# A change to a kernel

A Trainium2 kernel in Tile. Each change is traced through the code before it is run; then its result is given, and at the end why.

## The inputs

From the reference program:

~~~python
kernel_name = 'mk_gnn_preln_d1_gnn_r8_bad59f'
def setup_inputs(seed: int=0):
    np.random.seed(seed)
    _w = jnp.asarray
    def _rec_inputs():
        import jax
        import jax.numpy as jnp
        _gk = jax.random.key(seed)
        x = -0.0003713 + 1 * jax.random.normal(jax.random.fold_in(_gk, 1), (12500, 256), jnp.float32)
        src = jax.random.randint(jax.random.fold_in(_gk, 2), (200000,), 0, 12500, jnp.int32)
        dst = jnp.minimum((12500 * jax.random.uniform(jax.random.fold_in(_gk, 3), (200000,)) ** 2.0).astype(jnp.int32), 99999)
        _o = jnp.argsort(dst, stable=True)
        src = src[_o]
        dst = dst[_o]
        return (x, src, dst)
    x, src, dst = _rec_inputs()
    def _L0_gnn_setup():
        import jax, jax.numpy as jnp
        import numpy as np
        N, HID, HEADS = (6250, 256, 8)
        D = HID // HEADS
        E = 100000
        def _gnn_layer(x, edge_index, Wq, bq, Wk, bk, Wv, bv, Wskip, bskip, gamma, beta):
            n = x.shape[0]
            src, dst = (edge_index[0], edge_index[1])
            q = (x @ Wq + bq).reshape(n, HEADS, D)
            k = (x @ Wk + bk).reshape(n, HEADS, D)
            v = (x @ Wv + bv).reshape(n, HEADS, D)
            logits = jnp.einsum('ehd,ehd->eh', q[dst], k[src]) / jnp.sqrt(jnp.float32(D))
            seg_max = jax.ops.segment_max(logits, dst, num_segments=n)
            expv = jnp.exp(logits - seg_max[dst])
            denom = jax.ops.segment_sum(expv, dst, num_segments=n)
            attn = expv / denom[dst]
            agg = jax.ops.segment_sum(attn[:, :, None] * v[src], dst, num_segments=n)
            out = agg.reshape(n, HID) + (x @ Wskip + bskip)
            h = jax.nn.gelu(out, approximate=False)
            y = x + h
            mu = jnp.mean(y, axis=-1, keepdims=True)
            var = jnp.var(y, axis=-1, keepdims=True)
            return (y - mu) / jnp.sqrt(var + 1e-05) * gamma + beta
        key = jax.random.key(seed)
        ks = jax.random.split(key, 12)
        s = 0.02
        x = jax.random.normal(ks[0], (N, HID), dtype=jnp.float32)
        edge_index = jax.random.randint(ks[1], (2, E), 0, N, dtype=jnp.int64)
        Wq = jax.random.normal(ks[2], (HID, HID), dtype=jnp.float32) * s
        bq = jnp.zeros((HID,), dtype=jnp.float32)
        Wk = jax.random.normal(ks[3], (HID, HID), dtype=jnp.float32) * s
        bk = jnp.zeros((HID,), dtype=jnp.float32)
        Wv = jax.random.normal(ks[4], (HID, HID), dtype=jnp.float32) * s
        bv = jnp.zeros((HID,), dtype=jnp.float32)
        Wskip = jax.random.normal(ks[5], (HID, HID), dtype=jnp.float32) * s
        bskip = jnp.zeros((HID,), dtype=jnp.float32)
        gamma = jnp.ones((HID,), dtype=jnp.float32)
        beta = jnp.zeros((HID,), dtype=jnp.float32)
        return {'x': x, 'edge_index': edge_index, 'Wq': Wq, 'bq': bq, 'Wk': Wk, 'bk': bk, 'Wv': Wv, 'bv': bv, 'Wskip': Wskip, 'bskip': bskip, 'gamma': gamma, 'beta': beta}
    _L0_gnn_all = _L0_gnn_setup()
    _L0_gnn_in = {k: v for k, v in _L0_gnn_all.items() if k in ('Wq', 'bq', 'Wk', 'bk', 'Wv', 'bv', 'Wskip', 'bskip', 'gamma', 'beta')}
    del _L0_gnn_all
    return {'x': x, 'src': src, 'dst': dst, 'L0_gnn_Wq': _L0_gnn_in['Wq'], 'L0_gnn_bq': _L0_gnn_in['bq'], 'L0_gnn_Wk': _L0_gnn_in['Wk'], 'L0_gnn_bk': _L0_gnn_in['bk'], 'L0_gnn_Wv': _L0_gnn_in['Wv'], 'L0_gnn_bv': _L0_gnn_in['bv'], 'L0_gnn_Wskip': _L0_gnn_in['Wskip'], 'L0_gnn_bskip': _L0_gnn_in['bskip'], 'L0_gnn_gamma': _L0_gnn_in['gamma'], 'L0_gnn_beta': _L0_gnn_in['beta']}
~~~

## The kernel

This version passes the check below. Parts that the changes do not touch are left out, as marked.

~~~python
import math
from contextlib import ExitStack
import concourse.bass as bass
import concourse.tile as tile
from concourse import mybir
from concourse._compat import with_exitstack
from concourse.bass import ds
from concourse.masks import make_identity
F32 = mybir.dt.float32
BF16 = mybir.dt.bfloat16
I32 = mybir.dt.int32
AF = mybir.ActivationFunctionType
OP = mybir.AluOpType
AX = mybir.AxisListType
SP = mybir.EngineType.SP
PSUM = bass.MemoryType.PSUM
DRAM = bass.MemoryType.DRAM
P = 128
HEADS = 8
BIG = 1.0e38
OFF = 1 << 20
EPS = 1e-5
S = 8
K = 3
CH = K * P
WN = 64
NARROW = {0: 0, 2: 32, 1: 64, 3: 96}
WNN = 32
USED = {WNN: 30, WN: 60}
FIN_FIRST = 10
# ... lines 31 to 36 stand in the diff
@with_exitstack
def gnn_kernel(ctx: ExitStack, tc: tile.TileContext, x, src, dst, Wq, bq, Wk, bk, Wv, bv,
               Wskip, bskip, gamma, beta, out):
    nc = tc.nc
    N, HID = x.shape
    E = src.shape[0]
    D = HID // HEADS
    KC = HID // P
    SUMS = HEADS * (D + 1)
    KV = 2 * HID
    NBLK = N // P + 1
    NP = NBLK * P
    NB = next(n for n in (7, 6, 5, 4, 3, 2, 1) if NBLK % n == 0)
    assert HID % P == 0 and NP + P <= OFF and NBLK <= P and N > P
    dram = ctx.enter_context(tc.tile_pool(name="dram", bufs=1, space=DRAM))
    consts = ctx.enter_context(tc.tile_pool(name="consts", bufs=1))
    h_tab = dram.tile([NP + WN, HID], F32, name="h_tab")
    kv_tab = dram.tile([NP, KV], F32, name="kv_tab")
    ident = consts.tile([P, P], F32, name="ident")
    make_identity(nc, ident)
    w_s = consts.tile([P, KC, HID], F32, name="w_s")
    w_q = consts.tile([P, KC, HID], F32, name="w_q")
    one_row = consts.tile([3, P], BF16, name="one_row")
    b_q3 = consts.tile([3, 2, HID], BF16, name="b_q3")
    b_s3 = consts.tile([3, 2, HID], BF16, name="b_s3")
    nc.vector.memset(one_row, 1.0)
    gam = consts.tile([P, HID], F32, name="gam")
    b_o3 = consts.tile([3, 2, HID], BF16, name="b_o3")
    eps = consts.tile([P, 1], F32, name="eps")
    nc.vector.memset(eps, EPS)
    def weights(t, w):
        return nc.sync.dma_start(t, w.rearrange("(c p) n -> p c n", p=P))
    def rows(t, a):
        return nc.scalar.dma_start(t, bass.AP(tensor=a.tensor, offset=a.offset,
                                              ap=[[0, t.shape[0]], [1, HID]]))
    def pieces(b3, b, scale):
        with tc.tile_pool(name="pcs", bufs=1) as pool:
            left = pool.tile([3, 3, HID], F32, name="left")
            t = pool.tile([3, 3, HID], BF16, name="piece")
            own = pool.tile([3, 2], F32, name="piece_of")
            nc.gpsimd.iota(own, pattern=[[1, 2]], base=0, channel_multiplier=1,
                           allow_small_or_imprecise_dtypes=True)
            rows(left[:, 0, :], b)
            nc.vector.tensor_scalar(left[:, 0, :], left[:, 0, :], scale, None, op0=OP.mult)
            for i in range(3):
                nc.vector.tensor_copy(t[:, i, :], left[:, i, :])
                if i < 2:
                    nc.vector.tensor_tensor(left[:, i + 1, :], left[:, i, :], t[:, i, :],
                                            op=OP.subtract)
            nc.vector.tensor_scalar(own[:, 1:2], own[:, 0:1], 0.0, None, op0=OP.is_equal)
            nc.vector.tensor_scalar(left[:, 0, :], t[:, 0, :], own[:, 1:2], None, op0=OP.mult)
            for i in (1, 2):
                nc.vector.tensor_scalar(own[:, 1:2], own[:, 0:1], float(i), None,
                                        op0=OP.is_equal)
                nc.vector.scalar_tensor_tensor(left[:, 0, :], t[:, i, :], own[:, 1:2],
                                               left[:, 0, :], op0=OP.mult, op1=OP.add)
            for i in range(2):
                nc.vector.tensor_copy(b3[:, i, :], left[:, 0, :])
    def transposed(pool, psum, h):
        ps = psum.tile([P, KC, P], F32, name="ps_t")
        for c in range(KC):
            nc.tensor.transpose(ps[:, c, :], h[:, c * P:(c + 1) * P], ident)
        hT = pool.tile([P, KC, P], F32, name="hT")
        return hT, nc.scalar.copy(hT, ps)
    def norm_stats(pool, t, mean, rstd):
        n = t.shape[1]
        st = pool.tile([P, n, 6], F32, name="st")
        mv = pool.tile([P, n, 2], F32, name="mv")
        for b in range(n):
            nc.vector.bn_stats(st[:, b, :], t[:, b, :])
            nc.vector.bn_aggr(mv[:, b, :], st[:, b, :])
        nc.vector.tensor_copy(mean, mv[:, :, 0])
        nc.scalar.activation(rstd, mv[:, :, 1], AF.Sqrt, bias=eps)
        nc.vector.reciprocal(rstd, rstd)
    def project():
        last, turned, products = None, None, []
        def behind(ins, other):
            tc.add_manual_dep(ins.ins, other.ins.name, mybir.DependencyInfo(
                mybir.DependencyClass.NoSync, mybir.DependencyReason.DATA), reason="kept order")
        sizes = [1] * NBLK
# ... lines 117 to 119 left out
        with tc.tile_pool(name="proj_c", bufs=1) as cpool, \
# ... lines 121 to 138 left out
            for t, w in ((w_kv[:, :, :HID], Wk), (w_kv[:, :, HID:], Wv)):
                weights(t, w)
            x_in.append(load(starts[1], sizes[1]))
            for t, a in ((b_kv[:, :HID], bk), (b_kv[:, HID:], bv)):
                rows(t, a)
            def prepare(g):
                nonlocal last
                n = sizes[g]
                if g + 2 < len(sizes):
                    x_in.append(load(starts[g + 2], sizes[g + 2]))
# ... lines 149 to 171 left out
            for g, (b0, n) in enumerate(zip(starts, sizes)):
# ... lines 173 to 176 left out
                if g == 3:
                    for ins in [rows(gam, gamma)] + \
                            [weights(t, w) for t, w in ((w_q, Wq), (w_s, Wskip))]:
# ... lines 180 to 190 left out
                for b in range(n):
# ... lines 192 to 196 left out
                    products.append(ins)
# ... lines 198 to 204 left out
    def queries(q_tab):
        with tc.tile_pool(name="qry", bufs=2) as pool, \
                tc.tile_pool(name="qry_ps", bufs=2, space=PSUM) as psum:
            for b in range(NBLK):
# ... lines 209 to 217 left out
                nc.scalar.copy(q, ps)
                nc.sync.dma_start(q_tab[b * P:(b + 1) * P, :], q)
    def finish(pool, psum, n, xt, sums, weights, h, b_s, bet, o):
        den = pool.tile([P, n, HEADS], F32, name="den")
        nc.vector.tensor_scalar(den, weights, 1e-30, None, op0=OP.max)
# ... lines 223 to 246 left out
    NST = -(-(LEN + LEN // 128) // (CH - 1))
    KL = next(n for n in range(1, K + 1)
# ... lines 249 to 256 left out
    idx = pl.tile([P, S, K, NST], I32, name="idx")
# ... lines 258 to 331 left out
def make_plan(tc, pool, ep, psum, src, dst, N, LEN, NST, SLACK, NT, dram, ident, flag, idx, d0_row,
# ... lines 333 to 376 left out
    step = pool.tile([NST, 1], F32, name="step")
    nc.gpsimd.iota(step, pattern=[[0, 1]], base=0, channel_multiplier=STEP,
                   allow_small_or_imprecise_dtypes=True)
    at = pool.tile([NST, S], F32, name="at_f")
    nc.vector.tensor_scalar(at, begin[:, :S], step, None, op0=OP.add)
# ... lines 382 to 395 left out
    for s in range(S):
        ps = psum.tile([P, K, NST], F32, name="ps_i")
        for j in range(K):
            ins = nc.tensor.transpose(ps[:, j, :], sf[:, s, j * P:(j + 1) * P],
                                      ident[:NST, :NST])
            if j == 0:
                tc.add_manual_dep(
                    ins.ins, products[len(products) * (3 * S + s) // (6 * S)].ins.name,
                    mybir.DependencyInfo(mybir.DependencyClass.NoSync,
                                         mybir.DependencyReason.DATA), reason="kept order")
# ... lines 406 to 412 left out
    turn = pool.tile([NST, S], F32, name="turn")
    nc.vector.tensor_tensor(turn, df[:, :, CH - 1], last, op=OP.min)
    nc.vector.tensor_sub(turn, turn, d0)
# ... lines 416 to 420 left out
    line = pool.tile([1, 2, S], F32, name="line")
# ... lines 422 to 428 left out
    for i, w in enumerate((WNN, WN)):
# ... lines 430 to 504 left out
    ps = psum.tile([1, 3, P], F32, name="ps_w")
# ... lines 506 to 520 left out
    slot = pool.tile([NST, CH], F32, name="slot_n")
    nc.gpsimd.iota(slot, pattern=[[1, CH]], base=0, channel_multiplier=0,
                   allow_small_or_imprecise_dtypes=True)
# ... lines 524 to 532 left out
    for i, w in enumerate((WNN, WN)):
# ... lines 534 to 552 left out
    row(5, lambda t: nc.vector.tensor_tensor(t, dl, turn[:, :, None].to_broadcast([NST, S, CH]),
# ... lines 554 to 567 left out
    ps = psum.tile([2, P], F32, name="ps_w")
# ... lines 569 to 641 left out
def walk_streams(tc, N, HID, NST, KL, many, ident, idx, d0_row, slot_row, near, near_n, e_tab, pen_tab, h_tab,
                 kv_tab, table, x, out, w_q, w_s, one_row, b_q3, b_s3, b_o3, gam, eps):
    nc = tc.nc
    KV = kv_tab.shape[1]
# ... lines 646 to 653 left out
    def keep(ins):
        before = latest.get(ins.ins.engine)
        if before is not None:
            tc.add_manual_dep(ins.ins, before, mybir.DependencyInfo(
                mybir.DependencyClass.NoSync, mybir.DependencyReason.DATA), reason="kept order")
        latest[ins.ins.engine] = ins.ins.name
        return ins
# ... lines 661 to 664 left out
    class Pair:
# ... lines 666 to 676 left out
        def fetch(self):
# ... lines 678 to 680 left out
            for b, (node, row) in enumerate(zip(nodes, rows)):
# ... lines 682 to 689 left out
        def turn(self):
            ps = self.ps_h()
            for b in range(2):
                for c in range(KC):
                    self.keep(nc.tensor.transpose(ps[:, b, c, :], self.h[:, b, c * P:(c + 1) * P],
                                                  ident))
            self.hT = self.pool.tile([P, 2, KC, P], F32, name="hT")
            self.keep(nc.scalar.copy(self.hT, ps))
# ... lines 698 to 702 left out
        def skip(self):
            self.ps = self.ps_o()
            self.keep(nc.tensor.matmul(self.ps, one_row, b_s3, start=True, stop=False,
                                       skip_group_check=True))
            for b in range(2):
                for c in range(KC):
                    self.keep(nc.tensor.matmul(self.ps[:, b, :], self.hT[:, b, c, :], w_s[:, c, :],
                                               start=False, stop=False, skip_group_check=True))
        def add(self):
            for b in range(2):
                self.keep(nc.tensor.matmul(self.ps[:, b, :], ident, self.o[:, b, :], start=False,
                                           stop=True, skip_group_check=True))
# ... lines 715 to 725 left out
            self.rstd = self.pool.tile([P, 2], F32, name="rstd" + self.own, bufs=self.depth)
            self.keep(nc.scalar.activation(self.rstd, self.mv[:, :, 1], AF.Sqrt, bias=eps))
        def factors(self):
            self.nm = self.pool.tile([P, 2], F32, name="nm" + self.own, bufs=self.depth)
            self.keep(nc.vector.reciprocal(self.rstd, self.rstd))
            self.keep(nc.vector.scalar_tensor_tensor(self.nm, self.mv[:, :, 0], -1.0, self.rstd,
                                                     op0=OP.mult, op1=OP.mult))
        def normal(self):
            for b in range(2):
                self.keep(nc.scalar.activation(self.g[:, b, :], self.g[:, b, :], AF.Identity,
                                               scale=self.rstd[:, b:b + 1],
                                               bias=self.nm[:, b:b + 1]))
        def shifted(self):
            self.xb = hot_ps.tile([P, 2, HID], F32, name="ps_hot")
            self.keep(nc.tensor.matmul(self.xb, one_row, b_o3, start=True, stop=False,
                                       skip_group_check=True))
            for b in range(2):
                self.keep(nc.tensor.matmul(self.xb[:, b, :], ident, self.x[:, b, :], start=False,
                                           stop=True, skip_group_check=True))
        def scale(self):
            self.keep(nc.vector.tensor_mul(self.g, self.g,
                                           gam[:, None, :].to_broadcast([P, 2, HID])))
            self.keep(nc.vector.tensor_add(self.y, self.g, self.xb))
        def store(self, b):
            if b == 0 and not self.own:
                self.nodes = loaded(slot_row[0:1, self.m, 0:2], N - P)
            self.keep(nc.sync.dma_start(out[ds(self.nodes[b], P), :], self.y[:, b, :]))
    class Last(Pair):
        own, depth = "_l", 4
        def __init__(self, pool, m, room, ps_h, ps_o, keep):
            Pair.__init__(self, pool, m, ps_h, ps_o, keep)
            self.room = room
        def places(self):
            room = self.room
            self.sums = room[:, :2 * SUMS].rearrange("p (b d) -> p b d", b=2)
            self.x = room[:, 2 * SUMS:2 * SUMS + 2 * HID].rearrange("p (b d) -> p b d", b=2)
            self.h = room[:, 2 * SUMS + 2 * HID:2 * SUMS + 4 * HID].rearrange(
                "p (b d) -> p b d", b=2)
            self.o = self.g = self.sums[:, :, HEADS:]
            self.y = self.x
        def fetch_rows(self):
            self.places()
            self.nodes = loaded(slot_row[0:1, self.m, 0:2], N - P)
            for b, node in enumerate(self.nodes):
                self.keep(nc.sync.dma_start(self.x[:, b, :], x[ds(node, P), :]))
                self.keep(nc.sync.dma_start(self.h[:, b, :], h_tab[ds(node, P), :]))
        def find_sums(self):
            self.rows = loaded(slot_row[0:1, self.m, 2:4], S * NT - P)
        def fetch_sums(self):
            for b, row in enumerate(self.rows):
                self.keep(nc.sync.dma_start(self.sums[:, b, :], tab[ds(row, P), :]))
    rest = []
    with ExitStack() as es:
        def pool_of(name, bufs, **kw):
            return es.enter_context(tc.tile_pool(name=name, bufs=bufs, **kw))
        one = pool_of("wk1", 1)
        gath = pool_of("gath", 6)
        early = pool_of("early", 3)
        hold = pool_of("hold", 2)
        hot = pool_of("hot", 2)
        work = pool_of("work", 2)
        fin = pool_of("fin", 2)
        qe_ps = pool_of("qe_ps", 2, space=PSUM)
        hot_ps = pool_of("hot_ps", 2, space=PSUM)
        xt_ps = pool_of("xt_ps", 1, space=PSUM)
        ag_ps = pool_of("ag_ps", 1, space=PSUM)
        ones = one.tile([P, 1], F32, name="ones")
        nc.vector.memset(ones, 1.0)
        low0 = one.tile([SH, 1], F32, name="low0")
        nc.vector.memset(low0, -BIG)
        wden = []
        for i in range(2):
            t = one.tile([P, S, HEADS], F32, name=f"wden{i}")
            nc.vector.memset(t, 1.0)
            wden.append(t)
        def nodes(c):
            return loaded(d0_row[0:1, c * S:(c + 1) * S], N - 1)
        dummy = one.tile([1, 2], F32, name="dummy")
        nc.vector.memset(dummy, 1.0)
        def table_of(function):
# ... lines 806 to 811 stand in the diff
        def prefetch(c):
            g = step[c]
            g["et"] = early.tile([6 * S, CH], BF16, name="et")
            keep(nc.sync.dma_start(g["et"], e_tab[c]))
        def penalties(c):
            g = step[c]
            g["pen"] = early.tile([P, CH + 1], F32, name="pen", bufs=2)
            keep(nc.sync.dma_start(g["pen"], bass.AP(
                tensor=pen_tab.tensor, offset=pen_tab.offset + c * 2 * S * (CH + 1),
                ap=[[CH + 1, 2 * S], [0, HEADS], [1, CH + 1]])))
        def windows(c):
            hw = step[c]["hw"] = hold.tile([P, 3, HID], F32, name="hw")
            for s, node in enumerate(nodes(c)):
                i, at, w = where(s)
                keep(nc.sync.dma_start(hw[at:at + w, i, :], h_tab[ds(node, w), :]))
        def turn_windows(c, part):
            g = step[c]
            tiles = (range(1), range(1, 3))[part]
            ps = hot_ps.tile([P, 2, KC, P], F32, name="ps_hot")[:, :len(tiles)]
            for b, i in enumerate(tiles):
                for k in range(KC):
                    keep(nc.tensor.transpose(ps[:, b, k, :], g["hw"][:, i, k * P:(k + 1) * P],
                                             ident))
            g["hwT"] = hold.tile([P, 2, KC, P], F32, name="hwT", bufs=1)[:, :len(tiles)]
            keep(nc.scalar.copy(g["hwT"], ps))
        def queries(c, part):
            g = step[c]
            if part == 0:
                g["qw"] = hold.tile([P, 3, HID], F32, name="qw")
            tiles = (slice(0, 1), slice(1, 3))[part]
            n = tiles.stop - tiles.start
            ps = hot_ps.tile([P, 2, HID], F32, name="ps_hot")[:, :n]
            keep(nc.tensor.matmul(ps, one_row, b_q3[:, :n], start=True, stop=False,
                                  skip_group_check=True))
            for b in range(n):
                for k in range(KC):
                    keep(nc.tensor.matmul(ps[:, b, :], g["hwT"][:, b, k, :], w_q[:, k, :],
                                          start=False, stop=k == KC - 1, skip_group_check=True))
            keep(nc.scalar.copy(g["qw"][:, tiles, :], ps))
        def gather(c, j):
            t = gath.tile([P, S, KV], F32, name="kv")
            for s in range(S):
# ... lines 854 to 863 stand in the diff
            ps = hot_ps.tile([P, S * WN], F32, name="ps_hot")
            keep(nc.tensor.matmul(ps[:, :CH], near[:, i * P:(i + 1) * P], step[c]["et"],
                                  start=True, stop=True))
            keep(nc.scalar.activation(step[c]["to_e"][:, i, :], ps[:, :CH], AF.Relu, scale=-1.0,
                                      bias=ones))
        def hot_n(c, j):
            n = near_n.shape[1]
            if j == 0:
                step[c]["to_n"] = hot.tile([P, K, n], F32, name="to_n", bufs=1)
            ps = hot_ps.tile([P, S * WN], F32, name="ps_hot")[:, :n]
            keep(nc.tensor.matmul(ps, step[c]["et"][:, j * P:(j + 1) * P], near_n, start=True,
                                  stop=True))
            keep(nc.scalar.activation(step[c]["to_n"][:, j, :], ps, AF.Relu, scale=-1.0,
                                      bias=ones))
        def spread(c, j, half):
            g = step[c]
            ps = qe_ps.tile([P, 2, 2, HID], F32, name="ps_qe")
            for a in range(2):
                for b in range(2):
                    r = slice(b * WN, (b + 1) * WN)
                    keep(nc.tensor.matmul(ps[:, b, a, :],
                                          g["to_e"][r, 2 * half + a, j * P:(j + 1) * P],
                                          g["qw"][r, (half + a) * half, :], start=True, stop=True))
            g["qe", half] = ps
        def times(c, j, half):
            g = step[c]
            k = g["kv"][j][:, 4 * half:4 * half + 4, :HID].rearrange("p (a b) d -> p a b d", a=2)
            keep(nc.vector.tensor_tensor(k, g["qe", half].rearrange("p b a d -> p a b d"), k,
# ... lines 892 to 898 stand in the diff
                                             "p s (h d) -> p s h d", h=HEADS),
# ... lines 900 to 906 stand in the diff
                keep(nc.scalar.copy(g["xt"][:SH, 0:1],
                                    low0 if c == 0 else step[c - 1]["M"][:, CH - 1:]))
        def maxima(c):
            g = step[c]
            n = tiles_of(c) * P
            X, R, pen = g["xt"][:SH, :n], g["xt"][SH:, :n], g["pen"]
            M = g["M"] = work.tile([SH, CH], F32, name="M")[:, :n]
            W = g["W"] = work.tile([SH, CH], F32, name="W", bufs=1)[:, :n]
            keep(nc.vector.tensor_tensor_scan(R, pen[:SH, :n], X, -BIG, op0=OP.add, op1=OP.max))
            keep(nc.vector.tensor_tensor_scan(mirrored(M, 0, n), mirrored(pen[SH:, :], 1, n),
                                              mirrored(R, 0, n), -BIG, op0=OP.add, op1=OP.max))
            keep(nc.vector.tensor_tensor(W, X, M, op=OP.subtract))
            keep(nc.scalar.activation(W, W, AF.Exp))
        def turn_back(c):
            g = step[c]
            n = tiles_of(c)
            ps = g["xt"][:, :K * SH].rearrange("p (k n) -> p k n", k=K)
            for j in range(n):
                keep(nc.tensor.transpose(ps[:, j, :], g["W"][:, j * P:(j + 1) * P],
                                         ident[:SH, :SH]))
            g["w"] = work.tile([P, K, SH], F32, name="w", bufs=1)
            keep(nc.scalar.copy(g["w"][:, :n, :], ps[:, :n, :]))
# ... lines 929 to 938 stand in the diff
            wj = g["w"][:, j, :].rearrange("p (s h) -> p s h", s=S)
            keep(nc.vector.tensor_tensor(
                t[:, :, HEADS:].rearrange("p s (h d) -> p s h d", h=HEADS),
                wj[:, :, :, None].to_broadcast([P, S, HEADS, D]),
# ... lines 943 to 965 stand in the diff
            keep(nc.scalar.copy(g["sums"][:, i, :], ps))
            if c + 1 < NST:
                for s in streams:
                    at = where(s)[1]
                    keep(nc.scalar.copy(step[c + 1]["kv"][0][0:1, s, HID - HEADS:],
                                        ps[at:at + 1, :]))
            for s in streams:
# ... lines 973 to 978 stand in the diff
        assert all(len(ms) == 1 for c, ms in due.items() if c < NST)
        rest = due.get(NST - 1, []) + due.get(NST, [])
        extra = [m for m in rest if m >= SURE]
        rest = [m for m in rest if m < SURE]
        prefetch(0)
        penalties(0)
        windows(0)
# ... lines 986 to 992 stand in the diff
                prefetch(2)
        for i in range(S // 2):
            hot_e(0, i)
        for c in range(2):
            for part in range(2):
                turn_windows(c, part)
                queries(c, part)
# ... lines 1000 to 1012 stand in the diff
            turn(0, j)
        assert len(rest) <= 4
        lasts, banks = [], {}
        def room(i):
            if i % 2 == 0:
                room.tile = gath.tile([P, S, KV], F32, name="kv").rearrange("p s d -> p (s d)")
            half = S * KV // 2
            return room.tile[:, i % 2 * half:i % 2 * half + half]
        def bank(i):
            def get():
                if i % 2 == 0:
                    banks[i // 2] = qe_ps.tile([P, 2, 2, HID], F32, name="ps_qe")
                return banks[i // 2][:, i % 2]
            return get
        def last(i):
            if i < len(rest):
                lasts.append(Last(fin, rest[i], room(i),
                                  lambda: hot_ps.tile([P, 2, KC, P], F32, name="ps_hot"),
                                  bank(i), keep))
                lasts[i].fetch_rows()
        pair = before = None
        for c in range(NST - 1):
            pair_next = None
            if c in due:
                pair_next = Pair(fin, due[c][0],
                                 lambda: hot_ps.tile([P, 2, KC, P], F32, name="ps_hot"),
                                 lambda: ag_ps.tile([P, 2 * HID], F32, name="ps_a").rearrange(
                                     "p (b d) -> p b d", b=2),
# ... lines 1041 to 1069 stand in the diff
                before.store(0)
            if pair:
                pair.turn()
# ... lines 1073 to 1082 stand in the diff
                pair.divide()
            if pair_next:
                pair_next.fetch()
            if before:
                before.store(1)
            if c == NST - 2:
                for i in range(4):
                    last(i)
            if pair:
                pair.add()
            if c + 2 < NST:
# ... lines 1094 to 1100 stand in the diff
                queries(c + 2, 1)
# ... lines 1102 to 1122 stand in the diff
                    pair_next.skip()
            if pair:
                table_of(AF.Sqrt)
                pair.stats()
                pair.root()
                table_of(AF.Exp)
            if c == NST - 2:
                add_up(c, 2)
            before, pair = pair, pair_next
# ... lines 1132 to 1145 stand in the diff
            pair.divisors()
            pair.divide()
        if before:
# ... lines 1149 to 1155 stand in the diff
        if before:
            before.normal()
# ... lines 1158 to 1172 stand in the diff
            before.scale()
        for p in lasts:
            p.fetch_sums()
        if pair:
            pair.stats()
            pair.root()
            pair.factors()
            pair.normal()
            pair.shifted()
            pair.scale()
            table_of(AF.Gelu)
        for p in lasts[1:]:
            p.turn()
            p.skip()
        for p in (before, pair):
            if p:
                p.store(0)
                p.store(1)
        for p in lasts:
            p.divisors()
            p.divide()
            p.add()
            p.gelu()
        table_of(AF.Sqrt)
        for i in range(len(lasts) + 2):
            if i < len(lasts):
                lasts[i].stats()
                lasts[i].root()
            if 0 < i <= len(lasts):
                lasts[i - 1].factors()
                lasts[i - 1].normal()
                lasts[i - 1].shifted()
            if i > 1:
                lasts[i - 2].scale()
                lasts[i - 2].store(0)
                lasts[i - 2].store(1)
        if extra:
            with tc.If(many > 0):
                for m in extra:
                    p = Pair(fin, m, lambda: hot_ps.tile([P, 2, KC, P], F32, name="ps_hot"),
                             lambda: ag_ps.tile([P, 2 * HID], F32, name="ps_a").rearrange(
                                 "p (b d) -> p b d", b=2), lambda ins: ins)
                    for stage in (p.fetch, p.turn, p.skip, p.divisors, p.divide, p.add, p.gelu,
                                  p.stats, p.root, p.factors, p.normal, p.shifted, p.scale):
                        stage()
                    for b in range(2):
                        p.store(b)
def walk_partitions(tc, src, dst, N, NP, HID, ident, flag, q_tab, kv_tab, table, dram):
    nc = tc.nc
    E = src.shape[0]
    KV = kv_tab.shape[1]
    D = HID // HEADS
    SUMS = HID + HEADS
    ROW = SUMS + HEADS
    T = 8
    C = -(-E // (P * T)) * T
    NCHUNK = C // T
    NBLK = NP // P
    LASTROW = NP + P - 1
    SC = HEADS * (T + 1)
    sorted_d = dram.tile([P * C, 2], I32, name="sorted_d")
    walk = ExitStack()
    edge = walk.enter_context(tc.tile_pool(name="edge", bufs=1))
    dst_i = load_edges(nc, edge, dst, E, C, N, "dst_g")
    src_i = load_edges(nc, edge, src, E, C, 0, "src_g")
    with tc.tile_pool(name="zero", bufs=1) as pool:
        zero = pool.tile([P, 7, ROW], F32, name="zero_t")
        nc.vector.memset(zero, 0.0)
        for b0 in range(0, NBLK, 7):
            n = min(7, NBLK - b0)
            nc.scalar.dma_start(table[b0 * P:(b0 + n) * P, :].rearrange("(b p) d -> p b d", p=P),
                                zero[:, :n, :])
        first0 = pool.tile([P, ROW], F32, name="first0")
        nc.vector.memset(first0[:, :SUMS], 0.0)
        nc.vector.memset(first0[:, SUMS:], -BIG)
        nc.scalar.dma_start(table[NP:, :], first0)
    unsorted = nc.values_load(flag[0:1, 1:2], min_val=0, max_val=1)
    with tc.If(unsorted > 0):
        sort_edges(tc, src_i, dst_i, sorted_d, ident, NBLK)
    same = edge.tile([P, C], F32, name="same")
    slot = edge.tile([P, C], I32, name="slot")
# ... lines 1254 to 1271 left out
    for i in range(2):
        pen = edge.tile([P, SC + 1], F32, name=f"pen{i}")
        nc.vector.memset(pen, -BIG)
        PEN.append(pen)
    gath = walk.enter_context(tc.tile_pool(name="gath", bufs=3))
# ... lines 1277 to 1279 left out
    def gather(c):
        qt = gath.tile([P, T, HID], F32, name="qt")
        kvt = gath.tile([P, T, KV], F32, name="kvt")
        for j in range(T):
            t = c * T + j
            for o, tab, idx in ((qt, q_tab, dst_i), (kvt, kv_tab, src_i)):
                nc.gpsimd.indirect_dma_start(
                    out=o[:, j, :], out_offset=None, in_=tab[:, :],
                    in_offset=bass.IndirectOffsetOnAxis(ap=idx[:, t:t + 1], axis=0))
        loaded[c] = (qt, kvt)
    for c in range(min(2, NCHUNK)):
        gather(c)
    prev_m = prev_a = None
    scatters = []
    for c in range(NCHUNK):
        if c + 2 < NCHUNK:
            gather(c + 2)
        qt, kvt = loaded.pop(c)
        X = small.tile([P, HEADS, T + 1], F32, name="X")
        if c:
            nc.scalar.copy(X[:, :, 0], prev_m[:, :, T])
# ... lines 1301 to 1331 left out
        nc.scalar.copy(a4[:, :, :, D], w3)
        nc.scalar.copy(A[:, 1:, SUMS:], M[:, :, 1:].rearrange("p h t -> p t h"))
        for j in range(T):
# ... lines 1335 to 1337 left out
            if t < C - 1:
# ... lines 1339 to 1344 left out
                scatters.append(s)
        prev_m, prev_a = M, A
    with tc.tile_pool(name="mrg", bufs=1) as pool, \
# ... lines 1348 to 1357 left out
        ps = psum.tile([P, 2, P], F32, name="ps_lab")
# ... lines 1359 to 1387 left out
        step = pool.tile([P, P], F32, name="step")
        nc.gpsimd.iota(step, pattern=[[-1, P]], base=0, channel_multiplier=1,
                       allow_small_or_imprecise_dtypes=True)
        nc.vector.tensor_scalar(tri[:, 0], step, 0.0, None, op0=OP.is_gt)
        nc.vector.tensor_scalar(tri[:, 1], step, 0.0, None, op0=OP.is_ge)
        prior = pool.tile([P, 2], F32, name="prior")
        before = pool.tile([P, 2, P], F32, name="before")
# ... lines 1395 to 1398 left out
        where = pool.tile([P, 2], F32, name="where")
        nc.vector.scalar_tensor_tensor(where, prior, float(OFF), label, op0=OP.mult, op1=OP.add)
        where_i = pool.tile([P, 2], I32, name="where_i")
        nc.vector.tensor_copy(where_i, where)
# ... lines 1403 to 1414 left out
def sort_edges(tc, src_i, dst_i, sorted_d, ident, nblk):
    nc = tc.nc
    C = dst_i.shape[1]
    with tc.tile_pool(name="srt", bufs=1) as one, tc.tile_pool(name="srt2", bufs=2) as two, \
# ... lines 1419 to 1422 left out
        step = one.tile([P, P], F32, name="s_step")
        nc.gpsimd.iota(step, pattern=[[1, P]], base=0, channel_multiplier=-1,
                       allow_small_or_imprecise_dtypes=True)
        above = one.tile([P, P], F32, name="above")
        below = one.tile([P, P], F32, name="below")
        nc.vector.tensor_scalar(above, step, 0.0, None, op0=OP.is_gt)
        nc.vector.tensor_scalar(below, step, 0.0, None, op0=OP.is_lt)
# ... lines 1430 to 1456 left out
        ps_a = psum.tile([P, nblk], F32, name="ps_a")
        ps_b = psum.tile([P, nblk], F32, name="ps_b")
        nc.tensor.matmul(ps_a, above, base, start=True, stop=True)
# ... lines 1460 to 1466 left out
        with tc.For_i(0, C, 1) as i:
# ... lines 1468 to 1474 left out
            nc.scalar.copy(hlT, ps_t[:, 0, :])
# ... lines 1476 to 1484 left out
            at = two.tile([P, 1], I32, name="at")
# ... lines 1486 to 1499 left out
def kernel(**inputs):
# ... lines 1501 to 1507 left out
    for name in _INS:
        a = _np.ascontiguousarray(inputs[name])
        arrays[f"in_{name}_dram"] = a
        args.append(nc.dram_tensor(f"in_{name}_dram", a.shape, _mybir.dt.from_np(a.dtype),
                                   kind="ExternalInput").ap())
    args.append(nc.dram_tensor("out_0_dram", inputs['x'].shape, _mybir.dt.float32,
# ... lines 1514 to 1518 left out
~~~

## The check

Each version is built for the chip and then run in the instruction-level simulator with its race detector on. The run must end, and the outputs must be finite and agree with the reference within bounds. A version can fail by a data race, a semaphore race, a deadlock, NaN or inf, wrong values, a read of memory that it has not written, or a refusal by the build. The simulator fills memory that was never written with NaN and refuses most reads of bytes that still belong to an earlier tile. Tile gives a tile its slot at its first write; tiles of one tag take their slots in the order in which the code first writes them, while other ready work may be reordered; a deadlock over slots is found when the kernel is built.

## Change 1, to the kernel above

~~~diff
--- before.py
+++ after.py
@@ -31,6 +31,7 @@
 FIN_RATE = 39
 SURE = 50
 PAD = 127.0
+ORDER = (2, 0, 1)
 ROOM = 128
 NOWHERE = 96.0
 IN_RANGE = "every node's number in the tables made on the chip is clamped to the list of nodes"
@@ -806,6 +807,8 @@
             keep(nc.scalar.activation(dummy[:, 1:2], dummy[:, 0:1], function))
         def tiles_of(c):
             return KL if c == NST - 1 else K
+        def order(c):
+            return [j for j in ORDER if j < tiles_of(c)]
         step = [dict() for _ in range(NST + 3)]
         def where(s):
             return (0, NARROW[s], WNN) if s in NARROW else (s // 2 - 1, s % 2 * WN, WN)
@@ -854,10 +857,10 @@
                 nc.gpsimd.indirect_dma_start(
                     out=t[:, s, :], out_offset=None, in_=kv_tab[:, :],
                     in_offset=bass.IndirectOffsetOnAxis(ap=idx[:, s, j, c:c + 1], axis=0))
-            step[c].setdefault("kv", []).append(t)
-        def gather_next(c, j):
-            if c + 2 < NST and j < tiles_of(c + 2):
-                gather(c + 2, j)
+            step[c].setdefault("kv", {})[j] = t
+        def gather_next(c, n):
+            if c + 2 < NST and n < tiles_of(c + 2):
+                gather(c + 2, order(c + 2)[n])
         def hot_e(c, i):
             if i == 0:
                 step[c]["to_e"] = hot.tile([P, S // 2, CH], F32, name="to_e")
@@ -892,7 +895,7 @@
                                          op=OP.mult))
         def total(c, j):
             g = step[c]
-            if j == 0:
+            if j == order(c)[0]:
                 g["L"] = work.tile([P, K, SH], F32, name="L")
             keep(nc.vector.tensor_reduce(g["L"][:, j, :].rearrange("p (s h) -> p s h", s=S),
                                          g["kv"][j][:, :, :HID].rearrange(
@@ -900,7 +903,7 @@
                                          AX.X, OP.add))
         def turn(c, j):
             g = step[c]
-            if j == 0:
+            if j == order(c)[0]:
                 g["xt"] = xt_ps.tile([P, 512], F32, name="ps_x")
             keep(nc.tensor.transpose(g["xt"][:SH, j * P:(j + 1) * P], g["L"][:, j, :], ident))
             if j == 0:
@@ -929,10 +932,12 @@
         def weights(c):
             g = step[c]
             g["vw"] = [work.tile([P, S, SUMS], F32, name="vw", bufs=K) for _ in range(K)]
-            keep(nc.scalar.copy(wden[c % 2][0:1], g["kv"][0][0:1, :, HID - HEADS:HID]))
-            for j in range(1, tiles_of(c)):
-                keep(nc.scalar.copy(g["vw"][j][:, :, :HEADS],
-                                    g["w"][:, j, :].rearrange("p (s h) -> p s h", s=S)))
+            for j in order(c):
+                if j:
+                    keep(nc.scalar.copy(g["vw"][j][:, :, :HEADS],
+                                        g["w"][:, j, :].rearrange("p (s h) -> p s h", s=S)))
+        def carried(c):
+            keep(nc.scalar.copy(wden[c % 2][0:1], step[c]["kv"][0][0:1, :, HID - HEADS:HID]))
         def weigh(c, j):
             g = step[c]
             t = g["vw"][j]
@@ -943,23 +948,26 @@
                 g["kv"][j][:, :, HID:].rearrange("p s (h d) -> p s h d", h=HEADS), op=OP.mult))
             if j == 0:
                 keep(nc.vector.tensor_tensor(t[:, :, :HEADS], wj, wden[c % 2], op=OP.mult))
-        def add_up(c, i, tiles=range(K)):
+        def add_up_products(c, i, a=0, b=K):
             g = step[c]
+            tiles = order(c)
             streams = [s for s in range(S) if where(s)[0] == i]
-            if tiles[0] == 0:
+            if a == 0:
                 g["ps", i] = (hot_ps.tile([P, 2 * HID], F32, name="ps_hot")
                               if i == 1 or i == 2 and c > NST - 3 else
                               ag_ps.tile([P, 2 * HID], F32, name="ps_a"))[:, :SUMS]
             ps = g["ps", i]
-            for j in tiles:
+            for j in tiles[a:b]:
                 for s in streams:
                     _, at, w = where(s)
                     keep(nc.tensor.matmul(ps[at:at + w, :],
                                           g["to_n"][:, j, i * P + at:i * P + at + w],
-                                          g["vw"][j][:, s, :], start=j == 0,
-                                          stop=j == tiles_of(c) - 1, skip_group_check=True))
-            if tiles[-1] < tiles_of(c) - 1:
-                return
+                                          g["vw"][j][:, s, :], start=j == tiles[0],
+                                          stop=j == tiles[-1], skip_group_check=True))
+        def add_up_results(c, i):
+            g = step[c]
+            ps = g["ps", i]
+            streams = [s for s in range(S) if where(s)[0] == i]
             if i == 0:
                 g["sums"] = work.tile([P, 3, SUMS], F32, name="sums_w", bufs=1)
                 g["nodes"] = nodes(c)
@@ -973,6 +981,9 @@
                 _, at, w = where(s)
                 keep(nc.sync.dma_start(table[s, ds(g["nodes"][s], USED[w]), :],
                                        g["sums"][at + 1:at + 1 + USED[w], i, :]))
+        def add_up(c, i, a=0):
+            add_up_products(c, i, a)
+            add_up_results(c, i)
         due = {}
         for m in range(NPAIR):
             due.setdefault(min(NST, FIN_FIRST + m * FIN_RATE // 32), []).append(m)
@@ -986,7 +997,7 @@
         prefetch(1)
         penalties(1)
         for c in range(2):
-            for j in range(tiles_of(c)):
+            for j in order(c):
                 gather(c, j)
             if c == 0:
                 windows(1)
@@ -1000,13 +1011,13 @@
             if c == 0:
                 windows(2)
                 for half in range(2):
-                    spread(0, 0, half)
+                    spread(0, ORDER[0], half)
         for i in range(S // 2):
             hot_e(1, i)
-        for j in range(K - 1):
+        for j, after in zip(ORDER, ORDER[1:]):
             for half in range(2):
                 times(0, j, half)
-                spread(0, j + 1, half)
+                spread(0, after, half)
             total(0, j)
             if j == 0:
                 nc.vector.memset(step[0]["kv"][0][0:1, :, HID - HEADS:], 0.0)
@@ -1041,29 +1052,33 @@
                                  keep)
             if c + 3 < NST:
                 windows(c + 3)
+            now, then = ORDER, order(c + 1)
             for half in range(2):
-                times(c, K - 1, half)
-                spread(c + 1, 0, half)
-            total(c, K - 1)
-            turn(c, K - 1)
+                times(c, now[-1], half)
+                spread(c + 1, then[0], half)
+            total(c, now[-1])
+            turn(c, now[-1])
             if c:
-                weigh(c - 1, K - 1)
+                weigh(c - 1, now[-1])
                 gather_next(c - 1, K - 1)
             if before:
                 before.factors()
                 before.normal()
             if c + 2 < NST:
                 turn_windows(c + 2, 0)
-            if c:
-                add_up(c - 1, 0, range(K - 1, K))
-                add_up(c - 1, 1)
             maxima(c)
             if c:
+                add_up_products(c - 1, 0, K - 1)
+                add_up_products(c - 1, 1)
+            turn_back(c)
+            if c:
+                add_up_results(c - 1, 0)
+                add_up_results(c - 1, 1)
                 add_up(c - 1, 2)
-            turn_back(c)
+            weights(c)
             for j in range(K):
                 hot_n(c, j)
-            weights(c)
+            carried(c)
             if before:
                 before.shifted()
                 before.scale()
@@ -1073,10 +1088,10 @@
                 pair.divisors()
                 pair.skip()
             for half in range(2):
-                times(c + 1, 0, half)
-                spread(c + 1, 1, half)
-            total(c + 1, 0)
-            weigh(c, 0)
+                times(c + 1, then[0], half)
+                spread(c + 1, then[1], half)
+            total(c + 1, then[0])
+            weigh(c, now[0])
             gather_next(c, 0)
             if pair:
                 table_of(AF.Gelu)
@@ -1094,7 +1109,7 @@
                 queries(c + 2, 0)
             if pair:
                 pair.gelu()
-            turn(c + 1, 0)
+            turn(c + 1, then[0])
             if c + 2 < NST:
                 turn_windows(c + 2, 1)
                 hot_e(c + 2, 0)
@@ -1102,21 +1117,21 @@
                 for i in range(1, S // 2):
                     hot_e(c + 2, i)
             for half in range(2):
-                times(c + 1, 1, half)
-                if tiles_of(c + 1) == K:
-                    spread(c + 1, K - 1, half)
-            total(c + 1, 1)
-            turn(c + 1, 1)
-            weigh(c, 1)
+                times(c + 1, then[1], half)
+                if len(then) == K:
+                    spread(c + 1, then[-1], half)
+            total(c + 1, then[1])
+            turn(c + 1, then[1])
+            weigh(c, now[1])
             gather_next(c, 1)
-            add_up(c, 0, range(K - 1))
+            add_up_products(c, 0, 0, K - 1)
             if c + 2 < NST:
                 penalties(c + 2)
             if c + 3 < NST:
                 prefetch(c + 3)
             if c == NST - 2:
-                weigh(c, K - 1)
-                add_up(c, 0, range(K - 1, K))
+                weigh(c, now[-1])
+                add_up(c, 0, K - 1)
                 add_up(c, 1)
                 if pair_next:
                     pair_next.turn()
@@ -1132,14 +1147,15 @@
             if c > 1:
                 step[c - 2] = None
         c = NST - 1
-        for j in range(tiles_of(c)):
-            if tiles_of(c) == K and j < 2:
-                times(c, K - 1, j)
+        now = order(c)
+        for n, j in enumerate(now):
+            if len(now) == K and n < 2:
+                times(c, now[-1], n)
             hot_n(c, j)
-            if tiles_of(c) == K and j == 1:
-                total(c, K - 1)
-        if tiles_of(c) == K:
-            turn(c, K - 1)
+            if len(now) == K and n == 1:
+                total(c, now[-1])
+        if len(now) == K:
+            turn(c, now[-1])
         maxima(c)
         if pair:
             table_of(AF.Gelu)
@@ -1149,7 +1165,8 @@
             before.factors()
         turn_back(c)
         weights(c)
-        weigh(c, 0)
+        carried(c)
+        weigh(c, now[0])
         if pair:
             pair.add()
             pair.gelu()
@@ -1158,15 +1175,15 @@
             before.shifted()
         for p in lasts[:1]:
             p.turn()
-        for j in range(1, tiles_of(c) - 1):
+        for j in now[1:-1]:
             weigh(c, j)
         for i in range(3):
-            add_up(c, i, range(tiles_of(c) - 1))
-        weigh(c, tiles_of(c) - 1)
+            add_up_products(c, i, 0, len(now) - 1)
+        weigh(c, now[-1])
         for p in lasts:
             p.find_sums()
         for i in range(3):
-            add_up(c, i, range(tiles_of(c) - 1, tiles_of(c)))
+            add_up(c, i, len(now) - 1)
         for p in lasts[:1]:
             p.skip()
         if before:
~~~

### Trace

**Step 1. Hunks in order.**
- `ORDER = (2, 0, 1)`; `order(c)` filters it by `tiles_of(c)`.
- `gather`: `kv` becomes a dict keyed by j; `gather_next(c, n)` gathers `order(c+2)[n]` (tag `kv`, 6 slots).
- `total`, `turn`: `L` (work, 2 slots) and `xt` (`ps_x`, 1 slot) are allocated at `order(c)[0]`.
- `weights` loses the `wden` copy to the new `carried`.
- `add_up` splits into products and results; `start` and `stop` follow `tiles[0]` and `tiles[-1]`.
- Prologue: gathers, `spread`, `times` follow ORDER.
- Loop: `now`/`then` indices; `maxima`, the products, `turn_back` and the results are reordered; `weights` moves before `hot_n`, `carried` after it.
- Tail: the same with `now = order(NST-1)`.

**Step 2. Tag `kv`, 6 slots.** Can a gather wait for a slot that is freed only after its own use? The prologue writes step 0 tiles 2, 0, 1 and step 1 tiles 2, 0, 1, which fills all six. In trip c, `weigh(c, 2)` is the last read of `kv(c)[2]`, and `gather_next(c, 0)` then fetches `kv(c+2)[2]`. `weigh(c, 0)` frees `kv(c)[0]` and `kv(c+2)[0]` follows. In trip c+1, `weigh(c, 1)` precedes `gather_next(c, 2)`, which fetches `kv(c+2)[1]`. First uses: `times(c+2, 2)` and `times(c+2, 0)` in trip c+1, and `times(c+2, 1)` at the start of trip c+2. Each gather stands ahead of its reader.

With KL = 2, `order` gives [0, 1]. Gathers n = 0, 1 happen in trip NST-3, n = 2 is skipped, and `then[0]`, `then[1]` are 0, 1. The lines that set KL are left out. The two `room` tiles in trip NST-2 come after `weigh(NST-3, 1)` and `weigh(NST-2, 2)`, so two slots are free even with KL = 3.

**Step 3. The carry into `kv(c+1)[0]`.** `add_up_results(c, i)` writes `step[c + 1]["kv"][0][0:1, s, HID - HEADS:]`. This must come after `total(c+1, 0)`, which reads columns `:HID`, and before `carried(c+1)` and `weigh(c+1, 0)`.
- `total(c+1, 0)` is `total(c + 1, then[1])` late in trip c, or `then[0]` when KL = 2. The results of step c run in trip c+1. For c = NST-2 they run at the end of the same trip, behind `total(c + 1, then[1])`.
- In trip c+1, `add_up_results(c, 0)`, `(c, 1)` and `add_up(c, 2)` all precede `carried(c+1)`, and `weigh(c+1, now[1])` comes later still.
- Step 0: the prologue memset under `if j == 0` still follows `total(0, 0)`, since `zip` yields j = 2 and then j = 0.
- Tail: `carried(c)` stands before `weigh(c, now[0])`.

`wden[c % 2]` is read only in `weigh(c, 0)`, which is always after `carried(c)`.

**Step 4. `L` and `xt`.** `L(c+1)` is first written by `total(c+1, 2)`, which is also the allocating call. `xt` has one slot. `xt(c+1)` is allocated by `turn(c+1, then[0])`, after `maxima(c)` and `turn_back(c)`, the last users of `xt(c)`.

Does the carried maximum get overwritten? The copy into `xt[:SH, 0:1]` stays under `j == 0`, directly after the transpose of columns 0..127. The later transpose j = 1 writes columns 128..255 only. `step[c - 1]["M"]` was written earlier in the same trip by `maxima`. All three transposes precede `maxima(c+1)`.

**Step 5. Tag `vw`, 3 slots.** Does moving `weights(c)` create a cycle? All three `vw(c-1)` tiles are last read by the products of `add_up(c - 1, 2)`, and `weights(c)` follows that call. First writes are `vw[2]` and `vw[1]` on ScalarE, then `vw[0]` in `weigh(c, 0)`. All slots are released by PE instructions issued earlier in the kept order.

Every column is written before it is read. For j = 1, 2, `:HEADS` comes from `weights` and the rest from `weigh`; for j = 0 both parts come from `weigh`. The call `add_up_products(c, 0, 0, 2)` reads tiles [2, 0], both weighed in trip c. Tile 1 is weighed at the start of trip c+1, before `add_up_products(c, 0, 2)`.

**Step 6. Single-slot tags `w`, `to_n`, `W`.** `w(c)` is written in `turn_back(c)`, and the last reader of `w(c-1)`, `weigh(c - 1, 1)`, is earlier in the trip. `hot_n(c, 0)` allocates `to_n(c)` after the products of `add_up(c - 1, 2)`. `W(c-1)` was consumed by `turn_back(c-1)`. No writer precedes the release it needs.

**Step 7. PSUM slots.** `ps_a` has one slot. `ps(c, 0)` is opened late in trip c and read by `add_up_results(c, 0)` in trip c+1. The next `ps_a` tile is `ps(c, 2)`, which comes after that read. `pair.skip` follows, and its tile is finished by `pair.gelu` before `add_up_products(c+1, 0, 0, 2)`.

`ps_hot` has two slots. The tile from `turn_windows(c + 2, 0)` is freed by its own copy. `ps(c-1, 1)` is then held across `turn_back(c)`, which uses `xt` and allocates no `ps_hot`, and is read by `add_up_results(c - 1, 1)`. The condition `c > NST - 3` applies to steps NST-2 and NST-1, whose call sequences are unchanged. In the tail, the products' own tiles are two `ps_hot` tiles and one `ps_a` tile, live together, with no other `ps_hot` request between products and results.

**Step 8. Accumulation flags.** The Trainium skill, PSUM — Partial Sum Buffer, states that a start matmul clears the written-bits of the whole bank on the 32-partition quadrants it writes, and that two groups open at once in one bank and quadrant cannot both use a start matmul.
- i = 0: streams sit at partitions 0, 32, 64, 96 with width 32.
- i = 1, 2: streams sit at partitions 0 and 64 with width 64.

Each stream therefore owns its quadrants. `start=j == tiles[0]` falls on the first issued tile, which is 2, or 0 when KL = 2, and `stop` falls on tile 1. The slices `[0:2]` and `[2:3]` cover [2, 0, 1] once each. In the tail, `[0:len-1]` and `[len-1:3]` do the same. Only the order of the fp32 summation changes.

**Step 9. `ps_qe`, 2 slots.** Does `times` read the matching `spread`? Prologue: spread 2, times 2, spread 0, times 0, spread 1. Trip c: times(c, 1) with spread(c+1, 2); times(c+1, 2) with spread(c+1, 0); times(c+1, 0) with spread(c+1, 1). Each `times(j, half)` reads the latest `g["qe", half]`, spread for the same j, and each new spread follows the `times` that frees its slot.

**Step 10. Cross-engine order under `keep`.** The kept order on each engine is the code order, and every slot release traced above precedes its acquisition in the code, so no cycle forms. ScalarE now runs the `W` exponential, the copy of `w`, the result copies, the `weights` copies, the `hot_n` activations and `carried`. Each is an ordinary tracked access to a pool tile, with no manual semaphore added or removed. Shapes, engines and pool sizes are unchanged.

**Step 11. Forecast.** No fault was found. The riskiest access is the `wden` copy of the carried row. It is closed by `carried(c)` standing after `add_up(c - 1, 2)` and before `weigh(c, now[1])`. Next is the one-slot `ps_a`, closed by `add_up_results(c - 1, 0)` preceding `add_up(c - 1, 2)`. The version is expected to pass.

Verdict before the run: it passes the check (chance of passing: 88 in 100).

### Result

The version passed the check. It also gave the right result on a Trainium2 chip.

## Why change 1 passed

A near version deadlocked:

~~~text
DeadlockException: Deadlock detected!
Tile ps_a_2766 (needed by I-2767, InstMatmult from kernel.py::963) is waiting for a slot of tag 'ps_a' (without tag= or offset=, a tile's tag is its name) of pool 'ag_ps' (bufs=1); all of that tag's slots are held by ps_a_2623.
Tile vw_2731 (needed by I-2732, InstTensorCopy from kernel.py::937) is waiting for a slot of tag 'vw' (without tag= or offset=, a tile's tag is its name) of pool 'work' (bufs=3); all of that tag's slots are held by vw_2490, vw_2491, vw_2492.
[cut]
~~~

From that version to this one:

~~~diff
--- before.py
+++ after.py
@@ -1072,9 +1072,9 @@
                 add_up_products(c - 1, 1)
             turn_back(c)
-            weights(c)
             if c:
                 add_up_results(c - 1, 0)
                 add_up_results(c - 1, 1)
                 add_up(c - 1, 2)
+            weights(c)
             for j in range(K):
                 hot_n(c, j)
~~~

The fragile place is the position of `weights(c)`. It opens three `vw` tiles (`bufs=K`, 3 slots), and its first act is a kept ScalarE copy into one of them. All three slots belong to step c-1 until the matmuls of `add_up(c - 1, 2)` have read them. Those matmuls need the single `ps_a` slot, which the tile of `add_up_products(c - 1, 0, ...)` holds until the ScalarE copies in `add_up_results(c - 1, 0)` have read it.

The rule comes from the code: `keep` fixes the order of the instructions passed to it, on each engine, to the code order, so a kept instruction waiting for a slot must not stand ahead, on the same engine, of a kept instruction that leads to its release. Here `weights(c)` follows `add_up(c - 1, 2)`, as it did before the change.

The near version puts `weights(c)` ahead of the results. The message shows two links: `vw_2731` (copy I-2732) waits on `vw_2490`, `vw_2491`, `vw_2492`, and `ps_a_2766` (matmul I-2767) waits on `ps_a_2623`. The message is cut, so the closing link is likely, not named: the copy that frees `ps_a_2623` is kept behind I-2732 on ScalarE. Tile finds such a cycle while building, so no program reaches a chip.

The trace in hindsight. Step 5 decided it: `weights(c)` follows the last readers of `vw(c-1)`. Step 7 supplied the `ps_a` link, but the trace never joined the two, and step 11 ranked the `wden` copy first.

Step 2 is false at "two slots are free even with KL = 3". With KL = 3, `gather_next(c - 1, K - 1)` retakes the slot freed by `weigh(NST-3, 1)`; six tiles are live and `weigh(NST-2, 2)` frees one. Two are free only with KL = 2. Step 10's "every slot release traced above precedes its acquisition" inherits this for a second `room` tile.

Step 2 rested on the left-out KL. The result clears the `room` slots for this input; other values of KL are not run.

To carry over. When a call that opens tiles of a full tag is moved in a kernel that pins engine order with `keep`, find the last reader of the old tiles and follow every slot that reader needs. No instruction in the chain that leads to the slot the moved write takes may be kept behind that write on the same engine.
